# A change to a kernel

A Trainium2 kernel in raw Bass. Each change is traced through the code before it is run; then its result is given, and at the end why.

## The inputs

From the reference program:

~~~python
kernel_name = 'mk_audio_tower_d2_tok_audfeat256_r4_16f496'
~~~

The reference program's inputs, by name, type and shape:

~~~text
x: float32 [64, 375, 16]
L0_tok_W: float32 [64, 256]
L0_tok_b: float32 [64]
L0_tok_gamma: float32 [64]
L0_tok_beta: float32 [64]
L0_attn_Wq: float32 [64, 64]
L0_attn_bq: float32 [64]
L0_attn_Wk: float32 [64, 64]
L0_attn_bk: float32 [64]
L0_attn_Wv: float32 [64, 64]
L0_attn_bv: float32 [64]
L0_attn_Wl: float32 [64, 64]
L0_attn_bl: float32 [64]
L0_attn_gamma: float32 [64]
L0_attn_beta: float32 [64]
L0_ffn_router_w: float32 [32, 64]
L0_ffn_router_b: float32 [32]
L0_ffn_W1: float32 [32, 64, 16]
L0_ffn_b1: float32 [32, 16]
L0_ffn_W2: float32 [32, 16, 64]
L0_ffn_b2: float32 [32, 64]
L1_attn_kw1: float32 [64, 64]
L1_attn_kb1: float32 [64]
L1_attn_kw2: float32 [32, 64]
L1_attn_kb2: float32 [32]
L1_attn_qw1: float32 [64, 64]
L1_attn_qb1: float32 [64]
L1_attn_qw2: float32 [32, 64]
L1_attn_qb2: float32 [32]
L1_attn_vw: float32 [64, 64]
L1_attn_vb: float32 [64]
L1_ffn_sW1: float32 [64, 64]
L1_ffn_sb1: float32 [64]
L1_ffn_sW2: float32 [64, 128]
L1_ffn_sb2: float32 [128]
L1_ffn_sW3: float32 [128, 64]
L1_ffn_sb3: float32 [64]
L1_ffn_eW1: float32 [4, 64, 128]
L1_ffn_eb1: float32 [4, 128]
L1_ffn_eW2: float32 [4, 128, 64]
L1_ffn_eb2: float32 [4, 64]
L1_ffn_eW3: float32 [4, 64, 64]
L1_ffn_eb3: float32 [4, 64]
L1_ffn_gW: float32 [64, 4]
L1_ffn_gb: float32 [4]
~~~

## The kernel

This version passes the check below. Parts that the changes do not touch are left out, as marked.

~~~python
from contextlib import ExitStack
import numpy as np
import concourse.bass as bass
from concourse import mybir
B, SEQ, FEAT = 64, 375, 16
PATCH, STRIDE, D = 16, 8, 64
TOK = (SEQ - PATCH) // STRIDE + 1
BLOCKS = TOK + PATCH // STRIDE - 1
P = 128
HALVES = P // D
HB = B // HALVES
CHUNKS = 4
CB = HB // CHUNKS
CW = CB * TOK
PADW = CW + D - TOK
CJ = CB // 2
TT = 60
NT = CW // (2 * TT)
NE, NH = 32, 16
MT = NE * NH // P
KP = 32
SH1, SH2, EH1, EH2, EX = 64, 128, 128, 64, 4
BANKS = 8
BIG = 2.0 ** 100
EPS = 1e-5
PI = float(np.float32(np.pi))
# ... lines 27 to 29 left out
ALU = mybir.AluOpType
ACT = mybir.ActivationFunctionType
LN_EXP = "natural_log_exp_and_others"
AX = mybir.AxisListType
PACK = [
# ... lines 35 to 46 left out
COL, WIDTH = {}, dict(PACK)
# ... lines 48 to 51 left out
PACKW = _at
CUT1 = COL["mean"]
CUT2 = COL["router"]
HID_ACT, HID_DVE = (0, 1, 3, 5, 6), (2, 4, 7)
GT_AT, GATES_IN = 3, ((), (0, 1), (2,), (3,))
E1_ACT = ((0, 1, 3, 4, 5, 7), (0, 2, 4, 6), (0, 2, 4, 6), (0, 2, 4, 6))
RELU_ACT = 2
BN_AFTER = 1
OH_AT = 4
AHEAD = 2
def live(c):
    return 0 <= c < CHUNKS
def psum_plan():
    plan, uses, drains, release, count = {}, [0] * BANKS, [0] * BANKS, [0] * BANKS, 0
    readers = {"k": 2}
    def fill(tile, hold=8):
        nonlocal count
        b = release.index(min(release))
        after = drains[b] + readers.get(tile[0], 1)
        plan[tile] = (b, uses[b], drains[b], after)
        uses[b] += 1
        drains[b] = after
        release[b] = count + hold
        count += 1
# ... lines 76 to 90 left out
    for c in range(CHUNKS + 6):
# ... lines 92 to 98 left out
        if live(c - 1):
            fill(("moe", c - 1), 6)
        if live(c - 2):
            fill(("cen3", c - 2), 16)
# ... lines 103 to 134 left out
def audio_tower_kernel(nc, xblk, wpack, out):
    plan = psum_plan()
    each = range(CHUNKS)
    with ExitStack() as ctx:
        def sb(name, *free, dt=F32):
            return ctx.enter_context(nc.sbuf_tensor(name, [P, *free], dt))
        def sem(name):
            return ctx.enter_context(nc.semaphore(name))
        bank = [ctx.enter_context(nc.psum_tensor(f"bank{i}", [P, 512], F32)) for i in range(BANKS)]
        filled = [sem(f"filled{i}") for i in range(BANKS)]
        drained = [sem(f"drained{i}") for i in range(BANKS)]
        GT = CHUNKS * NT * HALVES
        W = sb("W", PACKW)
        X = sb("X", CHUNKS, HALVES, CB, BLOCKS)
# ... lines 149 to 190 left out
        xh, xl = (t[:, :, 0:CW].bitcast(F32R) for t in (e, q))
        lg = z[:, :, :].rearrange("p c n -> p (c n)")[:, 0:CHUNKS * NT * HALVES * NE].rearrange(
            "p (c g e) -> p c g e", c=CHUNKS, e=NE)
        hh, hlo = xs[:, 0, 0], xs[:, 0, 1]
        twice = hid[:, :, :, :].rearrange("p u i n -> p (u i n)")[:, 0:CHUNKS * CB * 2 * D].rearrange(
            "p (c g i m) -> p c g i m", c=CHUNKS, g=CB, i=2)
        k1, kf, q1, qf = x1, x1, e, e
        spent = X[:, :, :, :, :].rearrange("p c h b t -> p (c h b t)")[:, 0:2 * CHUNKS * CW]
        h1, h2 = (spent[:, i * CHUNKS * CW:(i + 1) * CHUNKS * CW].rearrange("p (c n) -> p c n", n=CW) for i in range(2))
        h3, x4, s1, s2, gT, res = h1, x1, z, (h0, h01), xs[:, 1, 0], h2
        ge = pT[:, :, :, :, :].rearrange("p c b h t -> p (c b h t)").rearrange("p (u i n) -> p u i n", u=2, i=4)
        e2 = diag[:, :, :, :, :].rearrange("p c b h t -> p (c b h t)").rearrange("p (u i n) -> p u i n", u=2, i=4)
        def w(name, lo=0, n=None, rows=slice(0, P)):
            n = WIDTH[name] if n is None else n
            return W[rows, COL[name] + lo:COL[name] + lo + n]
        x_loaded = [sem(f"x_loaded{c}") for c in each]
        w_loaded = [sem(f"w_loaded{i}") for i in range(3)]
        out_stored = sem("out_stored")
        CONSTANTS = 9
        constants = sem("constants")
        sq_ready = [sem(f"sq_ready{i}") for i in range(5)]
        ln_ready = [sem(f"ln_ready{i}") for i in range(5)]
        rstd_ready = [sem(f"rstd_ready{i}") for i in range(5)]
        y_step, y2_ready, h0_ready, h01_ready, h1_ready = (sem(n) for n in ("y_step", "y2_ready", "h0_ready", "h01_ready", "h1_ready"))
        max_ready, e_ready, sum_ready = sem("max_ready"), sem("e_ready"), sem("sum_ready")
        inv_ready = sem("inv_ready")
        p_ready = [sem(f"p{i}_ready") for i in range(2)]
        stats_ready, bn_step, bn_rstd, y_ready = (sem(n) for n in ("stats_ready", "bn_step", "bn_rstd", "y_ready"))
        route_step, oh_ready = [sem(f"route_step{c}") for c in each], sem("oh_ready")
        k_folded, q_folded, kf_ready, qf_ready = (sem(n) for n in ("k_folded", "q_folded", "kf_ready", "qf_ready"))
        weights_split, SPLITS1, SPLITS = sem("weights_split"), 7, 14
        xh_ready = sem("xh_ready")
        xl_ready = [sem(f"xl_ready{c}") for c in each]
        split_moved = [sem(f"split_moved{c}") for c in each]
        part_ready = sem("part_ready")
        gate_step, gate_exp, gp_ready = sem("gate_step"), sem("gate_exp"), sem("gp_ready")
        def ps(tile, rows=slice(0, P), n=CW):
            return bank[plan[tile][0]][rows, 0:n]
        def claim(pe, tile):
            b, use, before, _ = plan[tile]
            if use:
                pe.wait_ge(drained[b], before)
        def full(tile):
            return filled[plan[tile][0]]
        def arrived(eng, tile):
            b, use, _, _ = plan[tile]
            eng.wait_ge(filled[b], use + 1)
        def free(tile):
            return drained[plan[tile][0]]
        def evacuated(eng, tile):
            b, _, _, after = plan[tile]
            eng.wait_ge(drained[b], after)
        def y_wait(eng, c):
            eng.wait_ge(*((y_ready, c + 1) if c < RELU_ACT else (y2_ready, c - RELU_ACT + 1)))
        half = [slice(D * h, D * h + D) for h in range(HALVES)]
        block = ctx.enter_context(nc.Block())
        @block.sync
        def _(sp):
            sp.dma_start(W[:, 0:CUT1], wpack[:, 0:CUT1]).then_inc(w_loaded[0], 16)
            sp.dma_start(W[:, CUT1:CUT2], wpack[:, CUT1:CUT2]).then_inc(w_loaded[1], 16)
            for c in range(1, CHUNKS):
                sp.dma_start(X[:, c], xblk[:, c]).then_inc(x_loaded[c], 16)
            sp.dma_start(W[:, CUT2:PACKW], wpack[:, CUT2:PACKW]).then_inc(w_loaded[2], 16)
            for r in range(2):
                for c in each:
                    n = CHUNKS * r + c
                    if r:
                        arrived(sp, ("hid", c, HALVES * MT - 1))
                    for part, src, ready, count in ((0, xh, xh_ready, n + 1), (1, xl, xl_ready[c], r + 1)):
                        sp.wait_ge(ready, count)
                        for h in range(HALVES):
                            copies = 2 if r == 0 and part == 0 else 1
                            sp.dma_start(xs[half[part], 0:copies, h, c, :].bitcast(F32),
                                         src[half[h], c, :].bitcast(F32).rearrange("p (i n) -> p i n", i=1)
                                         .broadcast_to([D, copies, CW])).then_inc(split_moved[c], 16)
            for c in each:
                evacuated(sp, ("fin", c))
                sp.dma_start(out[:, c], res[:, c, :]).then_inc(out_stored, 16)
            sp.wait_ge(out_stored, 16 * CHUNKS)
        @block.tensor
        def _(pe):
            mm = nc.tensor.matmul
            def centre(i, src, c):
                t = (f"cen{i}", c)
                claim(pe, t)
                mm(ps(t), w("center"), src[:, c, 0:CW], start=True, stop=True).then_inc(full(t), 1)
            def centre_parts(i, c):
                t = (f"cen{i}", c)
                pe.wait_ge(weights_split, SPLITS)
                pe.wait_ge(part_ready, 2 * c + 2)
                claim(pe, t)
                mm(ps(t), center_r[:, :], hh[:, c, :], start=True, stop=False)
                mm(ps(t), center_r[:, :], hlo[:, c, :], start=False, stop=True).then_inc(full(t), 1)
            def variance(i, c):
                pe.wait_ge(sq_ready[i], c + 1)
                t = (f"var{i}", c)
                claim(pe, t)
                mm(ps(t), w("mean"), sq[:, c, :], start=True, stop=True).then_inc(full(t), 1)
            def values(t, x, weight):
                claim(pe, t)
                c = t[1]
                for b in range(CB):
                    j, s = b // 2, b % 2
                    last = mm(bank[plan[t][0]][half[s], j * P:j * P + P], x[:, c, b * TOK:b * TOK + D],
                              w(weight), start=True, stop=True)
                last.then_inc(full(t), 1)
            def products(t, stationary, diagonal):
                claim(pe, t)
                c = t[1]
                for b in range(CB):
                    j, s = b // 2, b % 2
                    last = mm(bank[plan[t][0]][half[s], 2 * j * TOK:2 * (j + 1) * TOK],
                              stationary[:, c, b * TOK:b * TOK + D], diagonal[:, c, b, :, :], start=True, stop=True)
                last.then_inc(full(t), 1)
            def weighted_values(t, pairs):
                claim(pe, t)
                c = t[1]
                for j in range(CJ):
                    for h in range(HALVES):
                        last = mm(bank[plan[t][0]][half[h], 2 * j * TOK:2 * (j + 1) * TOK],
                                  v[:, c, j, h, :], pairs[:, c, HALVES * j + h, :, :], start=True, stop=True)
                last.then_inc(full(t), 1)
            pe.wait_ge(w_loaded[0], 16)
            mm(bank[0][:, 0:2 * D], w("tokW"), w("center"), start=True, stop=True)
            mm(bank[0][:, 2 * D:2 * D + 1], w("center"), w("tokb"), start=True, stop=True).then_inc(full("setup"), 1)
            evacuated(pe, "setup")
            for s in range(CHUNKS + 9):
# ... lines 318 to 347 left out
                if live(s - 7):
                    c = s - 7
                    for i in range(2):
                        pe.wait_ge(p_ready[i], c + 1)
                    for j, n in enumerate(("pta", "ptb")):
                        claim(pe, (n, c))
                        for i in range(4):
# ... lines 355 to 392 left out
            def one_hot_rows(c):
                pe.wait_ge(oh_ready, c + 1)
                for h in range(HALVES):
                    t = ("oh", c, h)
                    claim(pe, t)
                    for u in range(NT):
                        last = mm(bank[plan[t][0]][half[1], 2 * u * TT:2 * (u + 1) * TT],
                                  onehot[:, c % 2, u, h].rearrange("p i e -> p (i e)"),
                                  ident_b[:, :].rearrange("p (s t) -> p s t", s=2)[:, :, 0:TT], start=True, stop=True)
                    last.then_inc(full(t), 1)
            def hidden(c, i):
                t = ("hid", c, i)
                claim(pe, t)
                mm(ps(t), w1s[:, 0, i % MT, :], xs[:, 0, i // MT, c, :], start=True, stop=False)
            def hidden_own(c, i):
                t = ("hid", c, i)
                mm(ps(t), w1s[:, 1, i % MT, :], xs[:, 1, i // MT, c, :], start=False, stop=True).then_inc(full(t), 1)
            for c in range(CHUNKS + 6):
# ... lines 411 to 425 left out
                if live(c - 1):
                    t = ("moe", c - 1)
                    claim(pe, t)
                    for h in range(HALVES):
# ... lines 430 to 434 left out
                               start=False, stop=(m == MT - 1))
                    last.then_inc(full(t), 1)
                if live(c - 2):
                    if c - 2 < CHUNKS - 1:
                        centre_parts(3, c - 2)
                    else:
                        evacuated(pe, ("moe", c - 2))
                        centre(3, h2, c - 2)
                if live(c - 3):
                    variance(3, c - 3)
                for n, behind in (("q1", 6), ("k1", 5)):
                    if live(c - behind):
                        t = (n, c - behind)
                        evacuated(pe, ("cen3", c - behind))
                        claim(pe, t)
                        mm(ps(t), w(n[0] + "w1"), x3[:, c - behind, 0:CW], start=True, stop=True).then_inc(full(t), 1)
                if c == 7:
                    values(("v3", 0), x3, "vw")
            for c in each:
                for n, first_layer, src in (("k2", "k1", k1), ("q2", "q1", q1)):
                    evacuated(pe, (first_layer, c))
                    claim(pe, (n, c))
                    mm(ps((n, c)), w(n[0] + "w2"), src[:, c, 0:CW], start=True, stop=True).then_inc(full((n, c)), 1)
            for c in range(1, CHUNKS):
                values(("v3", c), x3, "vw")
            for s in range(CHUNKS + 4):
                if live(s):
                    pe.wait_ge(kf_ready, s + 1)
                    pe.wait_ge(qf_ready, s + 1)
                    products(("st", s), kf, diag)
                if live(s - 1):
                    evacuated(pe, ("v3", s - 1))
                    evacuated(pe, ("st", s - 1))
                    weighted_values(("ret", s - 1), pT)
                if live(s - 2):
                    evacuated(pe, ("ret", s - 2))
                    centre(4, h3, s - 2)
                if live(s - 3):
                    variance(4, s - 3)
                if live(s - 4):
                    c = s - 4
                    evacuated(pe, ("cen4", c))
                    if c == 0:
                        claim(pe, "gate")
                    for i in range(2 * NT):
                        u, r = i // 2, i % 2
                        at0 = (c * NT + u) * HALVES * EX
                        last = mm(bank[plan["gate"][0]][half[r], at0:at0 + HALVES * EX], x4[:, c, i * TT:i * TT + D],
                                  w("gW"), start=True, stop=True)
                    if c == CHUNKS - 1:
                        last.then_inc(full("gate"), 1)
                    claim(pe, ("s1", c))
                    mm(ps(("s1", c)), w("sW1"), x4[:, c, 0:CW], start=True, stop=True).then_inc(full(("s1", c)), 1)
            for c in each:
                evacuated(pe, ("s1", c))
                for h, n in enumerate(("s2a", "s2b")):
                    claim(pe, (n, c))
                    mm(ps((n, c)), w("sW2", h * P, P), s1[:, c, :], start=True, stop=True).then_inc(full((n, c)), 1)
            for c in range(CHUNKS + 1):
                if c < CHUNKS:
                    pe.wait_ge(weights_split, SPLITS)
                    pe.wait_ge(split_moved[c], 128)
                    for i in range(HALVES * EX):
                        h, x = i // EX, i % EX
                        t = ("e1", c, i)
                        claim(pe, t)
                        mm(ps(t), e1s[:, 0, x, :], xs[:, 0, h, c, :], start=True, stop=False)
                        mm(ps(t), e1s[:, 1, x, :], xs[:, 0, h, c, :], start=False, stop=True).then_inc(full(t), 1)
                        if i == GT_AT:
# ... lines 504 to 512 left out
                if c:
# ... lines 514 to 525 left out
                        for pair in range(2):
                            i = 2 * h + pair
                            t = ("g", c - 1, i)
                            claim(pe, t)
                            mm(ps(t), gsel[:, i, :], gT[:, c - 1, :], start=True, stop=True).then_inc(full(t), 1)
                    t = ("fin", c - 1)
                    claim(pe, t)
                    mm(ps(t), b3s[:, :], gT[:, c - 1, :], start=True, stop=False)
                    for h, n in enumerate(("s2a", "s2b")):
                        evacuated(pe, (n, c - 1))
                        mm(ps(t, half[h]), w("sW3"), s2[h][:, c - 1, :], start=False, stop=False)
                    for pair in range(2):
                        for h in range(HALVES):
                            evacuated(pe, ("g", c - 1, 2 * h + pair))
                            last = mm(ps(t, half[h]), w("eW3", pair * D, D), ge[:, (c - 1) % 2, 2 * h + pair, :],
                                      start=False, stop=(pair == 1))
                    last.then_inc(full(t), 1)
        @block.scalar
        def _(act):
            f = nc.scalar.activation
            def square(i, tile, c, bias=0.0):
                arrived(act, (tile, c))
                f(sq[:, c, :], ps((tile, c)), ACT.Square, bias=bias).then_inc(sq_ready[i], 1)
            def log_variance(i, c):
                t = (f"var{i}", c)
                arrived(act, t)
                f(lnv[:, c, :], ps(t), ACT.Ln, bias=eps[:, 0:1]).then_inc(free(t), 1)
            def deviation(i, c):
                evacuated(act, (f"var{i}", c))
                f(rstd[:, c, :], lnv[:, c, :], ACT.Exp, scale=-0.5).then_inc(rstd_ready[i], 1)
            def split_hi(x, tile, c):
                evacuated(act, (tile, c))
                f(xh[:, c, :], x[:, c, 0:CW], ACT.Copy).then_inc(xh_ready, 1)
            act.dma_start(X[:, 0], xblk[:, 0]).then_inc(x_loaded[0], 16)
            def residual_hi(i, tile, h, c):
                evacuated(act, (tile, c))
                f(hh[:, c, :], h[:, c, :], ACT.Copy).then_inc(part_ready, 1)
            act.preload_act_table_set(LN_EXP)
            act.wait_ge(constants, 1)
            evacuated(act, "setup")
            for s in range(CHUNKS + 9):
                if live(s):
                    square(0, "tok", s, tokW[:, 2 * D:2 * D + 1])
                if live(s - 1):
                    log_variance(0, s - 1)
                if live(s - 1):
                    deviation(0, s - 1)
                if live(s - 2):
                    square(1, "cen1", s - 2)
                if live(s - 3):
                    log_variance(1, s - 3)
                if live(s - 3):
                    deviation(1, s - 3)
                if live(s - 4):
                    c = s - 4
                    act.wait_ge(w_loaded[1], 16)
                    arrived(act, ("q", c))
                    f(q[:, c, 0:CW], ps(("q", c)), ACT.Identity, bias=w("bq")).then_inc(free(("q", c)), 1)
                    act.wait_ge(constants, CONSTANTS)
                    arrived(act, ("k", c))
                    f(diag[half[1], c, :, 1, :], ps(("k", c), half[1]).rearrange("p (b t) -> p b t", t=TOK),
                      ACT.Identity, bias=w("bk", rows=half[1])).then_inc(free(("k", c)), 1)
                if live(s - 5):
                    c = s - 5
                    evacuated(act, ("s", c))
                    f(e[:, c, 0:CW], e[:, c, 0:CW], ACT.Exp, scale=1.0 / D).then_inc(e_ready, 1)
                    arrived(act, ("v", c))
                    f(v[:, c].rearrange("p j h d -> p (j h d)"), ps(("v", c), n=CB * D), ACT.Copy)\
                        .then_inc(free(("v", c)), 1)
                if live(s - 7):
                    c = s - 7
                    arrived(act, ("pta", c))
                    for r in range(2):
                        rows = slice(D * r, D * r + TOK)
                        last = f(pT[rows, c, 0:4, r, :],
                                 bank[plan[("pta", c)][0]][rows, :].rearrange("p (g s n) -> p g s n", s=2, n=D)[:, :, r, 0:TOK],
                                 ACT.Copy)
                    last.then_inc(free(("pta", c)), 1)
                if live(s - 9):
                    c = s - 9
                    act.wait_ge(stats_ready, c + 1)
                    f(hl[:, c, 0:CW], ps(("wl", c)), ACT.Identity, bias=w("bl")).then_inc(free(("wl", c)), 1)
            act.wait_ge(bn_step, 4)
            f(bn[:, 5:6], bank[plan["bn1"][0]][:, 1:2], ACT.Ln, bias=bn[:, 4:5]).then_inc(free("bn1"), 1)
            evacuated(act, "bn1")
            f(bn[:, 6:7], bn[:, 5:6], ACT.Exp, scale=-0.5).then_inc(bn_rstd, 1)
            act.wait_ge(bn_step, 6)
            for c in range(RELU_ACT):
                f(hl[:, c, 0:CW], hl[:, c, 0:CW], ACT.Relu, bias=bn[:, 8:9], scale=bn[:, 7:8]).then_inc(y_ready, 1)
            for s in range(CHUNKS + 4):
                if live(s):
                    square(2, "cen2", s)
                if live(s - 1):
                    log_variance(2, s - 1)
                    deviation(2, s - 1)
                if live(s - 2):
                    split_hi(x2, "cen2", s - 2)
            def route_rows(c):
                for h in range(HALVES):
                    t = ("oh", c, h)
                    arrived(act, t)
                    f(xs[half[1], 1, h, c, :], ps(t, half[1]), ACT.Copy).then_inc(free(t), 1)
            route_rows(0)
            for c in range(CHUNKS + 4):
                if 0 <= c - 2 < CHUNKS - 1:
                    residual_hi(3, "moe", h2, c - 2)
                if live(c):
                    if c >= 2:
                        arrived(act, ("moe", c - 2))
                    for i in HID_ACT:
                        t = ("hid", c, i)
                        arrived(act, t)
                        f(hid[:, c % 2, i, :], ps(t), ACT.Relu).then_inc(free(t), 1)
                        if i == OH_AT - 1 and live(c + 1):
                            route_rows(c + 1)
                if live(c - 2):
                    square(3, "cen3", c - 2)
                if live(c - 3):
                    log_variance(3, c - 3)
                    deviation(3, c - 3)
            act.preload_act_table(ACT.Tanh)
            for c in each:
                for n, dst in (("k1", k1), ("q1", q1)):
                    arrived(act, (n, c))
                    f(dst[:, c, 0:CW], ps((n, c)), ACT.Tanh, bias=w(n[0] + "b1")).then_inc(free((n, c)), 1)
            for c in each:
                for n, dst in (("k2", kf), ("q2", qf)):
                    arrived(act, (n, c))
                    f(dst[:, c, 0:CW], ps((n, c)), ACT.Tanh, bias=w(n[0] + "b2")).then_inc(free((n, c)), 1)
            act.preload_act_table(ACT.Sin)
            for c in each:
                act.wait_ge(k_folded, c + 1)
                f(kf[:, c, 0:CW], kf[:, c, 0:CW], ACT.Sin, bias=w("sbias"), scale=PI).then_inc(kf_ready, 1)
                act.wait_ge(q_folded, c + 1)
                for h in range(HALVES):
                    last = f(diag[half[h], c, :, h, :], qf[half[h], c, 0:CW].rearrange("p (b t) -> p b t", t=TOK),
                             ACT.Sin, bias=w("sbias", rows=half[h]), scale=PI)
                last.then_inc(qf_ready, 1)
            act.preload_act_table_set(LN_EXP)
            for s in range(2, CHUNKS + 4):
# ... lines 666 to 677 left out
            for c in each:
                for h, n in enumerate(("s2a", "s2b")):
                    arrived(act, (n, c))
                    f(s2[h][:, c, :], ps((n, c)), ACT.Relu, bias=w("sb2")).then_inc(free((n, c)), 1)
            act.wait_ge(gate_step, 17)
            f(gs[:, 5, :], gs[:, 4, :], ACT.Exp).then_inc(gate_exp, 1)
            for c in range(CHUNKS + 1):
                if c < CHUNKS:
                    if c >= 2:
                        arrived(act, ("e2", c - 2, 3))
                    for i in E1_ACT[c]:
# ... lines 689 to 691 left out
                        if i == 4 and c == 1:
                            t = ("gt", 0)
                            arrived(act, t)
                            f(gT[:, 0, :], ps(t), ACT.Copy).then_inc(free(t), 1)
                if c:
                    for i in range(4):
# ... lines 698 to 703 left out
        def _(pool):
            pool.memset(eps[:, :], EPS).then_inc(constants, 1)
            for t in (x1, q, e, x2):
                pool.memset(t[:, :, CW:PADW], 0.0).then_inc(constants, 1)
            pool.memset(twice[:, :, :, :, TOK:D].rearrange("p c g i m -> p (c g i) m"), 0.0).then_inc(constants, 1)
            for t in (diag, pT):
                pool.memset(t[:, :, :, :, :], 0.0).then_inc(constants, 1)
            pool.memset(gp[:, :, :, :].bitcast(F32), 0.0).then_inc(constants, 1)
            for c in each:
                pool.wait_ge(h0_ready, c + 1)
                evacuated(pool, ("cen1", c))
                pool.tensor_tensor(h01[:, c, :], h0[:, c, :], x1[:, c, 0:CW], ALU.add).then_inc(h01_ready, 1)
            for c in each:
                pool.wait_ge(inv_ready, c + 1)
                pool.tensor_tensor(twice[:, c, :, 1, 0:TOK], e[:, c, 0:CW].rearrange("p (g m) -> p g m", m=TOK),
                                   rinv[:, c, :].rearrange("p (g o) -> p g o", o=1).broadcast_to([P, CB, TOK]),
                                   ALU.mult).then_inc(p_ready[1], 1)
            pool.wait_ge(w_loaded[1], 16)
            pool.tensor_copy(ident_b[:, :], w("ident")).then_inc(weights_split, 1)
            pool.wait_ge(w_loaded[2], 16)
            n = 1
            def split_lo(x, c, count):
                pool.wait_ge(xh_ready, count)
                pool.tensor_tensor(xl[:, c, :], x[:, c, 0:CW], xh[:, c, :], ALU.subtract).then_inc(xl_ready[c], 1)
            for name, dst in (("W1", w1s[:, 0].rearrange("p m k -> p (m k)")),
                              ("M1", w1s[:, 1].rearrange("p m k -> p (m k)")),
                              ("B2", b2s[:, :, :].rearrange("p h m -> p (h m)")),
                              ("ident", ident_r), ("center", center_r), ("gsel", gsel), ("eW1", e1s), ("eB3", b3s[:, :])):
                if name == "ident":
                    assert n == SPLITS1
                    for c in each:
                        split_lo(x2, c, c + 1)
                src = w(name)
                if name in ("ident", "center", "gsel"):
                    flat = dst[:, :] if name != "gsel" else dst[:, :, :].rearrange("p i m -> p (i m)")
                    pool.tensor_copy(flat, src).then_inc(weights_split, 1)
                    n += 1
                elif name in ("W1", "M1", "B2", "eB3"):
                    pool.tensor_copy(dst, src).then_inc(weights_split, 1)
                    n += 1
                    for rows in {"W1": (), "M1": (half[0], slice(D + NE, P)), "B2": (slice(D + NE, P),), "eB3": (half[1],)}[name]:
                        pool.wait_ge(weights_split, n)
                        pool.tensor_tensor(dst[rows], w(name, rows=rows), dst[rows], ALU.subtract)\
                            .then_inc(weights_split, 1)
                        n += 1
                else:
                    hi, lo = (dst[:, i].rearrange("p x m -> p (x m)") for i in range(2))
                    pool.tensor_copy(hi, src).then_inc(weights_split, 1)
                    n += 1
                    pool.wait_ge(weights_split, n)
                    pool.tensor_tensor(lo, src, hi, ALU.subtract).then_inc(weights_split, 1)
                    n += 1
                pool.wait_ge(weights_split, n)
            assert n == SPLITS
            for c in range(CHUNKS - 1):
                pool.wait_ge(part_ready, 2 * c + 1)
                pool.tensor_tensor(hlo[:, c, :], h2[:, c, :], hh[:, c, :], ALU.subtract).then_inc(part_ready, 1)
            for c in each:
                split_lo(x4, c, CHUNKS + c + 1)
        @block.vector
        def _(dve):
            tt, ts, stt = nc.vector.tensor_tensor, nc.vector.tensor_scalar, nc.vector.scalar_tensor_tensor
            def across(column, n):
                return column.rearrange("p (g o) -> p g o", o=1).broadcast_to([column.shape[0], column.shape[1], n])
            def normalise(i, dst, c):
                dve.wait_ge(rstd_ready[i], c + 1)
                t = (f"cen{i}", c)
                tt(dst[:, c, 0:CW], ps(t), rstd[:, c, :], ALU.mult).then_inc(free(t), 1)
            arrived(dve, "setup")
            nc.vector.tensor_copy(tokW[:, :], bank[0][:, 0:2 * D + 1]).then_inc(free("setup"), 1)
            evacuated(dve, "setup")
            for s in range(CHUNKS + 10):
                if live(s - 1):
                    c = s - 1
                    dve.wait_ge(rstd_ready[0], c + 1)
                    t = ("tok", c)
                    stt(out=z[:, c, :], in0=ps(t), scalar=tokW[:, 2 * D:2 * D + 1], in1=rstd[:, c, :],
                        op0=ALU.add, op1=ALU.mult).then_inc(free(t), 1)
                    evacuated(dve, t)
                    ts(h0[:, c, :], z[:, c, :], w("tokg"), w("tokbeta"), ALU.mult, ALU.add).then_inc(h0_ready, 1)
                if live(s - 3):
                    normalise(1, x1, s - 3)
                if live(s - 4):
                    c = s - 4
                    dve.wait_ge(w_loaded[1], 16)
                    dve.wait_ge(constants, CONSTANTS)
                    arrived(dve, ("k", c))
                    ts(diag[half[0], c, :, 0, :], ps(("k", c), half[0]).rearrange("p (b t) -> p b t", t=TOK),
                       w("bk", rows=half[0]), None, ALU.add).then_inc(free(("k", c)), 1)
                if live(s - 5):
                    c = s - 5
                    arrived(dve, ("s", c))
                    scores = ps(("s", c)).rearrange("p (b m) -> p b m", b=CB)
                    nc.vector.reduce_max(mx[:, c, :], scores, AX.X).then_inc(max_ready, 1)
                    dve.wait_ge(max_ready, c + 1)
                    tt(e[:, c, 0:CW].rearrange("p (b m) -> p b m", b=CB), scores, across(mx[:, c, :], TOK),
                       ALU.subtract).then_inc(free(("s", c)), 1)
                if live(s - 6):
                    c = s - 6
                    ec = e[:, c, 0:CW].rearrange("p (b m) -> p b m", b=CB)
                    dve.wait_ge(e_ready, c + 1)
                    nc.vector.reduce_sum(rsum[:, c, :], ec, AX.X).then_inc(sum_ready, 1)
                    dve.wait_ge(sum_ready, c + 1)
                    nc.vector.reciprocal(rinv[:, c, :], rsum[:, c, :]).then_inc(inv_ready, 1)
                    dve.wait_ge(inv_ready, c + 1)
                    tt(twice[:, c, :, 0, 0:TOK], ec, across(rinv[:, c, :], TOK), ALU.mult).then_inc(p_ready[0], 1)
                if live(s - 7):
                    c = s - 7
                    arrived(dve, ("ptb", c))
                    for r in range(2):
                        rows = slice(D * r, D * r + TOK)
                        last = nc.vector.tensor_copy(
                            pT[rows, c, 4:8, r, :],
                            bank[plan[("ptb", c)][0]][rows, :].rearrange("p (g s n) -> p g s n", s=2, n=D)[:, :, r, 0:TOK])
# ... lines 818 to 822 left out
                if live(s - 9):
                    c = s - 9
                    arrived(dve, ("wl", c))
                    nc.vector.bn_stats(stats[:, c, :], ps(("wl", c))).then_inc(stats_ready, 1)
            dve.wait_ge(stats_ready, CHUNKS)
            nc.vector.bn_aggr(bn[:, 0:2], stats[:, :, :]).then_inc(bn_step, 1)
            arrived(dve, "bn1")
            mean = bank[plan["bn1"][0]][:, 0:1]
            tt(bn[:, 3:4], bn[:, 0:1], mean, ALU.subtract).then_inc(bn_step, 1)
            stt(out=bn[:, 2:3], in0=mean, scalar=-1.0, in1=w("bl"), op0=ALU.mult, op1=ALU.subtract).then_inc(bn_step, 1)
            dve.wait_ge(bn_step, 2)
            stt(out=bn[:, 4:5], in0=bn[:, 3:4], scalar=bn[:, 3:4], in1=eps[:, 0:1], op0=ALU.mult, op1=ALU.add)\
# ... lines 835 to 851 left out
            def logits(c):
                t = ("lg", c)
                arrived(dve, t)
                tt(lg[:, c].rearrange("p (u h) e -> p u (h e)", u=NT),
                   ps(t, n=NT * HALVES * NE).rearrange("p (u g) -> p u g", u=NT),
                   w("routerb").rearrange("p (o g) -> p o g", o=1).broadcast_to([P, NT, HALVES * NE]),
                   ALU.add).then_inc(free(t), 1)
            def largest(c):
                evacuated(dve, ("lg", c))
                nc.vector.reduce_max(lmx[:, c, :], lg[:, c], AX.X).then_inc(route_step[c], 1)
            def mark(c):
                dve.wait_ge(route_step[c], 1)
                tt(first[:, c], lg[:, c], across(lmx[:, c, :], NE), ALU.is_equal).then_inc(route_step[c], 1)
            def rank_marks(c):
                dve.wait_ge(route_step[c], 2)
                by_tile = first[:, c].rearrange("p (u h) e -> p u (h e)", u=NT)
                tt(by_tile, by_tile, w("rank").rearrange("p (o g) -> p o g", o=1).broadcast_to([P, NT, HALVES * NE]),
                   ALU.mult).then_inc(route_step[c], 1)
            def first_rank(c):
                dve.wait_ge(route_step[c], 3)
                nc.vector.reduce_max(lmx[:, c, :], first[:, c], AX.X).then_inc(route_step[c], 1)
            def one_hot(c):
                dve.wait_ge(route_step[c], 4)
                if c >= 2:
                    arrived(dve, ("oh", c - 2, 1))
                groups = NT * HALVES
                tt(onehot[:, c % 2].rearrange("p u h i e -> p (u h) i e"),
                   first[:, c].rearrange("p g (i e) -> p g i e", i=1).broadcast_to([P, groups, 2, NE]),
                   lmx[:, c, :].rearrange("p (g i e) -> p g i e", i=1, e=1).broadcast_to([P, groups, 2, NE]),
                   ALU.is_equal).then_inc(oh_ready, 1)
# ... lines 882 to 908 left out
            for c in range(CHUNKS + 4):
                if live(c):
                    if c >= 2:
                        arrived(dve, ("moe", c - 2))
                    for i in HID_DVE:
                        t = ("hid", c, i)
# ... lines 915 to 917 left out
                        one_hot(3)
                if live(c - 1):
                    t = ("moe", c - 1)
                    arrived(dve, t)
                    stt(out=h2[:, c - 1, :], in0=ps(t), scalar=0.0, in1=h1[:, c - 1, :],
                        op0=ALU.max, op1=ALU.add).then_inc(free(t), 1)
                if live(c - 3):
                    normalise(3, x3, c - 3)
            def layer1_values(c):
                t = ("v3", c)
                arrived(dve, t)
                tt(v[:, c].rearrange("p j h d -> p (j h d)"), ps(t, n=CB * D), w("vb"), ALU.add).then_inc(free(t), 1)
            layer1_values(0)
            for c in each:
                for n, folded, dst in (("k2", k_folded, kf), ("q2", q_folded, qf)):
                    evacuated(dve, (n, c))
                    stt(out=dst[:, c, 0:CW], in0=dst[:, c, 0:CW], scalar=w("fold"), in1=dst[:, c, 0:CW],
                        op0=ALU.mult, op1=ALU.min).then_inc(folded, 1)
            for c in range(1, CHUNKS):
                layer1_values(c)
            for s in range(CHUNKS + 4):
                if live(s):
                    t = ("st", s)
                    arrived(dve, t)
                    for r in range(2):
                        rows = slice(D * r, D * r + TOK)
                        last = tt(pT[rows, s, :, r, :], ps(t, rows).rearrange("p (g n) -> p g n", n=TOK),
                                  w("causal", rows=rows).rearrange("p (o n) -> p o n", o=1).broadcast_to([TOK, CB, TOK]),
                                  ALU.mult)
                    last.then_inc(free(t), 1)
                if live(s - 1):
                    t = ("ret", s - 1)
                    arrived(dve, t)
                    tt(h3[:, s - 1, :], ps(t), h2[:, s - 1, :], ALU.add).then_inc(free(t), 1)
                if live(s - 3):
                    normalise(4, x4, s - 3)
            arrived(dve, "gate")
            G = slice(0, P)
            tt(gl[G].rearrange("p (t h) e -> p t (h e)", h=HALVES),
               ps("gate", G, GT * EX).rearrange("p (t g) -> p t g", g=HALVES * EX),
               w("gb", rows=G).rearrange("p (o g) -> p o g", o=1).broadcast_to([P, GT // HALVES, HALVES * EX]),
               ALU.add).then_inc(free("gate"), 1)
            evacuated(dve, "gate")
            rank = w("grank", 0, EX, G).rearrange("p (o e) -> p o e", o=1).broadcast_to([P, GT, EX])
            nc.vector.reduce_max(gs[G, 0, :], gl[G], AX.X).then_inc(gate_step, 1)
            dve.wait_ge(gate_step, 1)
            tt(gl[G], gl[G], across(gs[G, 0, :], EX), ALU.subtract).then_inc(gate_step, 1)
            dve.wait_ge(gate_exp, 1)
            nc.vector.reduce_sum(gs[G, 1, :], ga[G], AX.X).then_inc(gate_step, 1)
            dve.wait_ge(gate_step, 3)
            nc.vector.reciprocal(gs[G, 2, :], gs[G, 1, :]).then_inc(gate_step, 1)
            dve.wait_ge(gate_step, 4)
            tt(ga[G], ga[G], across(gs[G, 2, :], EX), ALU.mult).then_inc(gate_step, 1)
            dve.wait_ge(gate_step, 5)
            nc.vector.reduce_max(gs[G, 0, :], ga[G], AX.X).then_inc(gate_step, 1)
            dve.wait_ge(gate_step, 6)
            tt(gc[G], ga[G], across(gs[G, 0, :], EX), ALU.is_equal).then_inc(gate_step, 1)
            dve.wait_ge(gate_step, 7)
            tt(gc[G], gc[G], rank, ALU.mult).then_inc(gate_step, 1)
            dve.wait_ge(gate_step, 8)
            nc.vector.reduce_max(gs[G, 3, :], gc[G], AX.X).then_inc(gate_step, 1)
            dve.wait_ge(gate_step, 9)
            tt(gm1[G], gc[G], across(gs[G, 3, :], EX), ALU.is_equal).then_inc(gate_step, 1)
            dve.wait_ge(gate_step, 10)
            stt(out=gl[G], in0=gm1[G], scalar=-2.0, in1=ga[G], op0=ALU.mult, op1=ALU.add).then_inc(gate_step, 1)
            dve.wait_ge(gate_step, 11)
            nc.vector.reduce_max(gs[G, 1, :], gl[G], AX.X).then_inc(gate_step, 1)
            dve.wait_ge(gate_step, 12)
            tt(gc[G], gl[G], across(gs[G, 1, :], EX), ALU.is_equal).then_inc(gate_step, 1)
            dve.wait_ge(gate_step, 13)
            tt(gc[G], gc[G], rank, ALU.mult).then_inc(gate_step, 1)
            dve.wait_ge(gate_step, 14)
            nc.vector.reduce_max(gs[G, 3, :], gc[G], AX.X).then_inc(gate_step, 1)
            dve.wait_ge(gate_step, 15)
            tt(gm2[G], gc[G], across(gs[G, 3, :], EX), ALU.is_equal).then_inc(gate_step, 1)
            tt(gs[G, 4, :], gs[G, 1, :], gs[G, 0, :], ALU.subtract).then_inc(gate_step, 1)
            dve.wait_ge(gate_exp, 2)
            ts(gs[G, 6, :], gs[G, 5, :], 1.0, None, ALU.add).then_inc(gate_step, 1)
            dve.wait_ge(gate_step, 18)
            nc.vector.reciprocal(gs[G, 2, :], gs[G, 6, :]).then_inc(gate_step, 1)
            dve.wait_ge(gate_step, 19)
            tt(gs[G, 7, :], gs[G, 5, :], gs[G, 2, :], ALU.mult).then_inc(gate_step, 1)
# ... lines 1000 to 1008 left out
            gates = gates.rearrange("p t (r g) -> p t r g", r=1).broadcast_to([P, CHUNKS * NT, 2, HALVES * EX])
            nc.vector.tensor_copy(hi, gates).then_inc(gate_step, 1)
            dve.wait_ge(gate_step, 24)
            tt(lo, gates, hi, ALU.subtract).then_inc(gp_ready, 1)
            for c in range(CHUNKS + 1):
                if c < CHUNKS:
                    if c >= 2:
                        arrived(dve, ("e2", c - 2, 3))
                    for i in range(HALVES * EX):
# ... lines 1018 to 1022 left out
                        if i == 5 and c:
                            t = ("gt", c)
                            arrived(dve, t)
                            nc.vector.tensor_copy(gT[:, c, :], ps(t)).then_inc(free(t), 1)
                if c:
                    for i in range(4):
# ... lines 1029 to 1033 left out
                    arrived(dve, t)
                    stt(out=res[:, c - 1, :], in0=ps(t), scalar=w("sb3"), in1=h3[:, c - 1, :],
                        op0=ALU.add, op1=ALU.add).then_inc(free(t), 1)
def pack_weights(a):
    pack = np.zeros((P, PACKW), np.float32)
    def put(name, block, row=0, lo=0):
        pack[row:row + block.shape[0], COL[name] + lo:COL[name] + lo + block.shape[1]] = block
    def both(name, block):
        for h in range(HALVES):
            put(name, block, D * h, block.shape[1] * h)
    def column(name, vec, lo=0):
        for r in range(0, P, len(vec)):
            put(name, vec[:, None], r, lo)
# ... lines 1047 to 1060 left out
    pack[:, COL["avg"]:COL["avg"] + P] = np.tile(np.float32(0.5) * eye, (2, 2))
    put("ident", np.eye(P, dtype=np.float32))
    both("router", a["L0_ffn_router_w"].T)
    put("routerb", np.tile(a["L0_ffn_router_b"], (P, HALVES)))
    put("rank", np.tile(np.arange(NE, 0, -1, dtype=np.float32), (P, HALVES)))
# ... lines 1066 to 1078 left out
    for n in "kq":
        both(n + "w1", a[f"L1_attn_{n}w1"].T)
        both(n + "w2", np.tile(a[f"L1_attn_{n}w2"].T, (1, 2)))
# ... lines 1082 to 1084 left out
    put("vb", np.tile(a["L1_attn_vb"], (P, CB)))
# ... lines 1086 to 1091 left out
    put("gb", np.tile(a["L1_ffn_gb"], (P, HALVES)))
    put("grank", np.tile(np.arange(EX, 0, -1, dtype=np.float32), (P, HALVES)))
# ... lines 1094 to 1113 left out
def kernel(**inputs):
# ... lines 1115 to 1120 left out
    args = [nc.dram_tensor(n, v.shape, F32, kind="ExternalInput").ap() for n, v in arrays.items()]
    out = nc.dram_tensor("out", (P, CHUNKS, CW), F32, kind="ExternalOutput").ap()
# ... lines 1123 to 1127 left out
~~~

## The check

Each version is built for the chip and then run in the instruction-level simulator with its race detector on. The run must end, and the outputs must be finite and agree with the reference within bounds. A version can fail by a data race, a semaphore race, a deadlock, NaN or inf, wrong values, a read of memory that it has not written, or a refusal by the build. The simulator fills memory that was never written with NaN and refuses most reads of bytes that still belong to an earlier tile.

## Change 1, to the kernel above

~~~diff
--- before.py
+++ after.py
@@ -222,7 +222,7 @@
         xh_ready = sem("xh_ready")
         xl_ready = [sem(f"xl_ready{c}") for c in each]
         split_moved = [sem(f"split_moved{c}") for c in each]
-        part_ready = sem("part_ready")
+        hh_ready, hlo_ready = ([sem(f"{n}_ready{i}") for i in range(2)] for n in ("hh", "hlo"))
         gate_step, gate_exp, gp_ready = sem("gate_step"), sem("gate_exp"), sem("gp_ready")
         def ps(tile, rows=slice(0, P), n=CW):
             return bank[plan[tile][0]][rows, 0:n]
@@ -277,7 +277,7 @@
             def centre_parts(i, c):
                 t = (f"cen{i}", c)
                 pe.wait_ge(weights_split, SPLITS)
-                pe.wait_ge(part_ready, 2 * c + 2)
+                pe.wait_ge(hlo_ready[i - 3], c + 1)
                 claim(pe, t)
                 mm(ps(t), center_r[:, :], hh[:, c, :], start=True, stop=False)
                 mm(ps(t), center_r[:, :], hlo[:, c, :], start=False, stop=True).then_inc(full(t), 1)
@@ -466,7 +466,9 @@
                     evacuated(pe, ("v3", s - 1))
                     evacuated(pe, ("st", s - 1))
                     weighted_values(("ret", s - 1), pT)
-                if live(s - 2):
+                if 0 <= s - 2 < CHUNKS - 1:
+                    centre_parts(4, s - 2)
+                elif s - 2 == CHUNKS - 1:
                     evacuated(pe, ("ret", s - 2))
                     centre(4, h3, s - 2)
                 if live(s - 3):
@@ -557,9 +559,6 @@
                 evacuated(act, (tile, c))
                 f(xh[:, c, :], x[:, c, 0:CW], ACT.Copy).then_inc(xh_ready, 1)
             act.dma_start(X[:, 0], xblk[:, 0]).then_inc(x_loaded[0], 16)
-            def residual_hi(i, tile, h, c):
-                evacuated(act, (tile, c))
-                f(hh[:, c, :], h[:, c, :], ACT.Copy).then_inc(part_ready, 1)
             act.preload_act_table_set(LN_EXP)
             act.wait_ge(constants, 1)
             evacuated(act, "setup")
@@ -628,7 +627,8 @@
             route_rows(0)
             for c in range(CHUNKS + 4):
                 if 0 <= c - 2 < CHUNKS - 1:
-                    residual_hi(3, "moe", h2, c - 2)
+                    evacuated(act, ("moe", c - 2))
+                    f(hh[:, c - 2, :], h2[:, c - 2, :], ACT.Copy).then_inc(hh_ready[0], 1)
                 if live(c):
                     if c >= 2:
                         arrived(act, ("moe", c - 2))
@@ -755,9 +755,10 @@
                     n += 1
                 pool.wait_ge(weights_split, n)
             assert n == SPLITS
-            for c in range(CHUNKS - 1):
-                pool.wait_ge(part_ready, 2 * c + 1)
-                pool.tensor_tensor(hlo[:, c, :], h2[:, c, :], hh[:, c, :], ALU.subtract).then_inc(part_ready, 1)
+            for i, h in enumerate((h2, h3)):
+                for c in range(CHUNKS - 1):
+                    pool.wait_ge(hh_ready[i], c + 1)
+                    pool.tensor_tensor(hlo[:, c, :], h[:, c, :], hh[:, c, :], ALU.subtract).then_inc(hlo_ready[i], 1)
             for c in each:
                 split_lo(x4, c, CHUNKS + c + 1)
         @block.vector
@@ -949,6 +950,9 @@
                     t = ("ret", s - 1)
                     arrived(dve, t)
                     tt(h3[:, s - 1, :], ps(t), h2[:, s - 1, :], ALU.add).then_inc(free(t), 1)
+                    if s - 1 < CHUNKS - 1:
+                        evacuated(dve, t)
+                        nc.vector.tensor_copy(hh[:, s - 1, :], h3[:, s - 1, :]).then_inc(hh_ready[1], 1)
                 if live(s - 3):
                     normalise(4, x4, s - 3)
             arrived(dve, "gate")
~~~

### Trace

1. The hunks, in the diff's order.
   - Semaphores: `part_ready` goes. `hh_ready[0..1]` and `hlo_ready[0..1]` come.
   - PE `centre_parts`: the wait becomes `hlo_ready[i - 3] >= c + 1`.
   - PE layer 1: `cen4` chunks 0, 1, 2 go through `centre_parts(4, s - 2)`. Chunk 3 keeps `evacuated` on `ret` and `centre(4, h3, 3)`.
   - ACT: `residual_hi` is deleted.
   - ACT: its body is inlined for `h2`, incrementing `hh_ready[0]`.
   - Pool: the `hlo` loop runs twice, over `h2` then `h3`.
   - DVE: after each `h3` chunk 0..2, `evacuated(dve, t)` and a `tensor_copy` into `hh`, incrementing `hh_ready[1]`.

2. Names and counts. The generator yields two lists, for `hh` and `hlo`, of two semaphores each, with four distinct names. The net growth is three. The printed declarations total roughly 80 semaphores, below the 256 on the core, of which some are reserved. `centre_parts` is called with i = 3 and 4, so the index is 0 or 1. No SBUF tensor is added.

3. Layer 0 waits. The old count interleaved ACT and Pool on one semaphore: 1, 2, 3, 4, 5, 6. Now ACT alone raises `hh_ready[0]` to 1, 2, 3, and Pool waits for c + 1. Pool alone raises `hlo_ready[0]`, and PE waits for c + 1 in `centre_parts(3, c)`. For c = 0, ACT waits for `moe` 0 drained, writes `hh[:, 0]`, Pool writes `hlo[:, 0]`, and PE reads both. For c = 2 every count is 3. Each new semaphore has one incrementing engine, so no wait here can be met by another engine's increment.

4. Layer 1 producers. At DVE s = 1, `tt(h3[:, 0, :], ps(t), h2[:, 0, :], ALU.add)` raises `free(t)`. Is the copy that follows on the same engine safe? The Trainium skill (VectorE) warns that the DRAIN does not make a read-after-write safe without a semaphore. The line `evacuated(dve, t)` waits for `drained[b] >= after`, where `after` includes that add. Is the count met early? `arrived(dve, t)` already implies PE's claim of the bank, hence the earlier drains, and `ret` has one reader, this add. The read of `h3` is ordered. DVE s = 2 and s = 3 do the same for chunks 1 and 2; at s = 4 the guard `3 < 3` skips chunk 3, whose `hh` is not consumed.

5. Does the second write of `hh[:, c]` collide with layer 0 readers? `hh` is `xs[:, 0, 0]`. Its earlier accesses for chunk c are the SP copy, PE `hidden`, the `h2` copy by ACT, Pool's subtraction, and PE's `centre_parts(3, c)`. PE waits for `hlo_ready[0] >= c + 1` before that last one, which covers ACT's write and Pool's read. PE later issues `ret` c, and matmuls complete in program order by the Trainium skill (TensorE), so `filled` for `ret` c implies that `centre_parts(3, c)` is finished. DVE waits for it with `arrived(dve, t)` before writing. Chunk 2 follows the same chain. This closes by transitivity through PE.

6. Second write of `hlo[:, c]`, which is `xs[:, 0, 1]`. Pool waits for `hh_ready[1] >= c + 1`, raised by the DVE copy that stands behind `ret` c, itself behind PE's read of the old `hlo`. That wait also covers Pool's reads of `h3[:, c]`, since DVE waited for the add before the copy, and of `hh[:, c]`. Its own older write is ordered by the same chain.

7. PE reads in layer 1. `centre_parts(4, c)` waits for `hlo_ready[1] >= c + 1`: 1 at s = 2, 2 at s = 3, 3 at s = 4. The value covers Pool's write and, through Pool, DVE's `hh`. The dropped `evacuated(pe, ("ret", s - 2))` is implied, because DVE raises `hh_ready[1]` only after `ret` is drained. The `cen4` bank is still claimed. At s = 5 the last chunk keeps its explicit wait.

8. Does the second SP round overwrite `hh` or `hlo` too early? It writes `xs[half[part], 0:1, h, c]`, which is both `hh[:, c]` and `hlo[:, c]`. Part 0 waits for `xh_ready >= CHUNKS + c + 1`. The producer of those counts falls in the left-out ACT lines; the helper `split_hi` starts with `evacuated(act, (tile, c))`, and Pool's `split_lo(x4, c, CHUNKS + c + 1)` shows that the count stands for the copy of `x4[:, c]`. `x4[:, c]` comes from DVE's `normalise(4, x4, c)`, which needs `rstd_ready[4]`, hence `var4` c, issued by PE after `centre_parts(4, c)`. So PE has finished reading, and Pool finished before PE began. Part 1 waits for `xl_ready[c]` besides. This holds for c = 0 and c = 2; chunk 3 has no new access.

9. Could a cycle form among PE, DVE and Pool? DVE's additions wait only for its own drain. PE at s = 3 issues `st` 3 and `ret` 2, then waits for `hlo_ready[1] >= 2`, which needs DVE's chunk 1 copy at DVE s = 2. That DVE trip needs `st` 2 and `ret` 1, both issued by PE at s = 2. At PE s = 2 the wait is for 1, from DVE s = 1, needing `st` 1 and `ret` 0 from PE s = 1. At s = 4 PE waits for 3, from DVE s = 3, needing `st` 3 and `ret` 2 from PE s = 3. Every edge points backward. DVE reaches `normalise(4, x4, 0)` at s = 3, after all three copies.

10. Pool's queue. The three `h3` subtractions stand before `split_lo(x4, 0, 5)`. Their inputs come from DVE trips 1, 2 and 3 and need nothing from `xl_ready` or `split_moved`, whose consumers for this round are SP and the later `e1` loop on PE. The `h2` subtractions need counts from the earlier ACT loop. No hang.

11. Legality and values. `hh` already feeds a matmul with `center_r` and is read by Pool. SP bitcasts `xs` to F32, so its dtype is not F32; DVE already rounds with `nc.vector.tensor_copy(hi, gates)` and subtracts to form `lo`, the same form. All new vector operands are in SBUF on full partitions. `hlo` is formed from the stored `hh`, so rounding differences cancel; the sum keeps nearly all bits of `h3`. CW = 8 * 45 = 360 columns fits a 512-column bank, and the start flags are true then false, so the first matmul overwrites.

12. Is `center_r` still intact in layer 1? Its declaration is among lines 149 to 190, left out. The printed aliases (`s2`, `ge`, `e2`, `gT`, `res`, `twice` among them) do not name it, and printed writes after the weight splits do not touch it. Its entries should be 63/64 and -1/64, exact in a short mantissa, though the packing line is left out.

13. Weighing. No fault was found in the printed lines. The riskiest new access is DVE's overwrite of `hh[:, c]` beside the older Pool and PE reads; `arrived(dve, t)` on `ret`, behind PE's `hlo_ready[0]` wait, closes it. The residue is the unseen storage of `center_r`. The forecast is a pass.

Verdict before the run: it passes the check (chance of passing: 88 in 100).

### Result

The version passed the check.

## Why change 1 passed

A near version failed with a semaphore race:

~~~text
SemaphoreRace: DVE (I-2087) increments semaphore 175:part_ready1 from 2 to 3 and is not ordered after PE (I-864)'s wait for it >= 2, which can be met by Pool (I-1789) (incremented it to 2) and also by this update: on hardware the wait may pass after either.
~~~

From that version to this one:

~~~diff
--- before.py
+++ after.py
@@ -223,5 +223,5 @@
         xl_ready = [sem(f"xl_ready{c}") for c in each]
         split_moved = [sem(f"split_moved{c}") for c in each]
-        part_ready = [sem(f"part_ready{i}") for i in range(2)]
+        hh_ready, hlo_ready = ([sem(f"{n}_ready{i}") for i in range(2)] for n in ("hh", "hlo"))
         gate_step, gate_exp, gp_ready = sem("gate_step"), sem("gate_exp"), sem("gp_ready")
         def ps(tile, rows=slice(0, P), n=CW):
@@ -278,5 +278,5 @@
                 t = (f"cen{i}", c)
                 pe.wait_ge(weights_split, SPLITS)
-                pe.wait_ge(part_ready[i - 3], 2 * c + 2)
+                pe.wait_ge(hlo_ready[i - 3], c + 1)
                 claim(pe, t)
                 mm(ps(t), center_r[:, :], hh[:, c, :], start=True, stop=False)
@@ -629,5 +629,5 @@
                 if 0 <= c - 2 < CHUNKS - 1:
                     evacuated(act, ("moe", c - 2))
-                    f(hh[:, c - 2, :], h2[:, c - 2, :], ACT.Copy).then_inc(part_ready[0], 1)
+                    f(hh[:, c - 2, :], h2[:, c - 2, :], ACT.Copy).then_inc(hh_ready[0], 1)
                 if live(c):
                     if c >= 2:
@@ -758,6 +758,6 @@
             for i, h in enumerate((h2, h3)):
                 for c in range(CHUNKS - 1):
-                    pool.wait_ge(part_ready[i], 2 * c + 1)
-                    pool.tensor_tensor(hlo[:, c, :], h[:, c, :], hh[:, c, :], ALU.subtract).then_inc(part_ready[i], 1)
+                    pool.wait_ge(hh_ready[i], c + 1)
+                    pool.tensor_tensor(hlo[:, c, :], h[:, c, :], hh[:, c, :], ALU.subtract).then_inc(hlo_ready[i], 1)
             for c in each:
                 split_lo(x4, c, CHUNKS + c + 1)
@@ -953,5 +953,5 @@
                     if s - 1 < CHUNKS - 1:
                         evacuated(dve, t)
-                        nc.vector.tensor_copy(hh[:, s - 1, :], h3[:, s - 1, :]).then_inc(part_ready[1], 1)
+                        nc.vector.tensor_copy(hh[:, s - 1, :], h3[:, s - 1, :]).then_inc(hh_ready[1], 1)
                 if live(s - 3):
                     normalise(4, x4, s - 3)
~~~

The change holds because each new semaphore has one incrementing engine. The place most likely to break was the handshake for `hh` and `hlo` in layer 1, where DVE now makes `hh` and Pool makes `hlo`.

In the near version both raised `part_ready[1]`. Pool's subtraction for chunk 0 took it to 2, and PE waited for `2 * c + 2`, which is 2 at c = 0. DVE's copies run ahead of Pool: its chunk 1 copy waits for `ret` 1, which PE issues before that wait, so nothing orders DVE's increment after it. The message says so: DVE "increments semaphore 175:part_ready1 from 2 to 3 and is not ordered after PE (I-864)'s wait for it >= 2", a wait that Pool's or DVE's update can meet. With two DVE increments and none from Pool, PE could read `hlo[:, 0]` before it was written.

Here `pe.wait_ge(hlo_ready[i - 3], c + 1)` counts Pool's increments alone, and `pool.wait_ge(hh_ready[i], c + 1)` counts those of ACT (i = 0) or DVE (i = 1) alone. The rule comes from the message: a wait must not be one that either of two differing, unordered increments can meet in the other's place.

On a chip. No chip run of this version is shown, and a pass in the simulator leaves that open.

The trace in hindsight. The forecast was right. Step 3 states the deciding fact, "Each new semaphore has one incrementing engine", though under layer 0; steps 4 to 7 name the layer 1 producers, DVE and Pool, without saying that a shared count would race. Step 5 closes the overwrite of `hh` through `arrived(dve, t)` and PE's earlier wait.

Step 13 is false in "The residue is the unseen storage of `center_r`": step 8 also rested on left-out ACT lines for `xh_ready`, and step 12 guessed the entries of `center`. The clean run settles for the simulator that layer 1's use of `center_r` gives values within bounds and that SP's second round does not race with the new accesses.

To carry over. When a second engine becomes a producer in a handshake, check for each semaphore whether increments from two engines, unordered with each other, can run ahead of a wait. A separate count for each producer lets the consumer's wait name the one it needs.
